# A change to a kernel

A Trainium2 kernel in raw Bass. Each change is traced through the code before it is run; then its result is given, and at the end why.

## The inputs

From the reference program:

~~~python
kernel_name = 'mk_decoder_preln_d4_seqx_r8_fec6e7'
~~~

The reference program's inputs, by name, type and shape:

~~~text
x: float32 [8, 256, 128]
ctx_1024: float32 [8, 512, 128]
mask_SxS2_bf1: bool [256, 512]
mask_BxS2_ik0: int32 [8, 512]
L0_attn_w_qkv: float32 [128, 3072]
L0_attn_w_out: float32 [1024, 128]
L0_attn_b_out: float32 [128]
L0_xattn_Wq: float32 [128, 128]
L0_xattn_bq: float32 [128]
L0_xattn_Wk: float32 [128, 128]
L0_xattn_bk: float32 [128]
L0_xattn_Wv: float32 [128, 128]
L0_xattn_bv: float32 [128]
L0_xattn_Wo: float32 [128, 128]
L0_xattn_bo: float32 [128]
L0_ffn_gate_w: float32 [8, 128]
L0_ffn_w13_weight: float32 [8, 512, 128]
L0_ffn_w2_weight: float32 [8, 128, 256]
L1_attn_Wq: float32 [128, 128]
L1_attn_bq: float32 [128]
L1_attn_Wk: float32 [128, 128]
L1_attn_bk: float32 [128]
L1_attn_Wv: float32 [128, 128]
L1_attn_bv: float32 [128]
L1_xattn_Wq: float32 [128, 128]
L1_xattn_bq: float32 [128]
L1_xattn_Wk: float32 [128, 128]
L1_xattn_bk: float32 [128]
L1_xattn_Wv: float32 [128, 128]
L1_xattn_bv: float32 [128]
L1_ffn_W_r: float32 [128, 128]
L1_ffn_W_k: float32 [128, 128]
L1_ffn_W_v: float32 [128, 128]
L1_ffn_mu_r: float32 [128]
L1_ffn_mu_k: float32 [128]
L2_attn_W_qkv: float32 [128, 384]
L2_attn_b_qkv: float32 [384]
L2_attn_W_proj: float32 [128, 128]
L2_attn_b_proj: float32 [128]
L2_xattn_Wq: float32 [128, 128]
L2_xattn_bq: float32 [128]
L2_xattn_Wk: float32 [128, 128]
L2_xattn_bk: float32 [128]
L2_xattn_Wv: float32 [128, 128]
L2_xattn_bv: float32 [128]
L2_xattn_Wo: float32 [128, 128]
L2_xattn_bo: float32 [128]
L2_ffn_clip_x: float32 [1]
L2_ffn_clip_down: float32 [1]
L2_ffn_w_gate: float32 [352, 128]
L2_ffn_w_up: float32 [352, 128]
L2_ffn_w_down: float32 [128, 352]
L3_attn_W_q: float32 [128, 128]
L3_attn_b_q: float32 [128]
L3_attn_W_k: float32 [128, 128]
L3_attn_b_k: float32 [128]
L3_attn_W_v: float32 [128, 128]
L3_attn_b_v: float32 [128]
L3_attn_W_o: float32 [128, 128]
L3_attn_b_o: float32 [128]
L3_xattn_Wq: float32 [128, 128]
L3_xattn_Wk: float32 [128, 128]
L3_xattn_Wv: float32 [128, 128]
L3_xattn_Wo: float32 [128, 128]
L3_xattn_Wg: float32 [128, 128]
L3_xattn_bg: float32 [128]
L3_ffn_qweights: int32 [6, 128, 128]
L3_ffn_scales: float32 [6, 128, 8]
L3_ffn_biases: float32 [6, 128]
L3_ffn_lora_a: float32 [6, 32, 128]
L3_ffn_lora_b: float32 [6, 128, 32]
L3_ffn_ln_gamma: float32 [3, 128]
L3_ffn_ln_beta: float32 [3, 128]
~~~

## The kernel

This version passes the check below. Parts that the changes do not touch are left out, as marked.

~~~python
from contextlib import ExitStack
import numpy as np
import concourse.bass as bass
from concourse import mybir
F32 = mybir.dt.float32
BF16 = mybir.dt.bfloat16
U8 = mybir.dt.uint8
I32 = mybir.dt.int32
ALU = mybir.AluOpType
ACT = mybir.ActivationFunctionType
X = mybir.AxisListType.X
ENG = mybir.EngineType
P = 128
B, S, SC, D = 8, 256, 512, 128
T = B * S
TC = B * SC
NT = 512
H, DH = 16, 8
# ... lines 19 to 34 left out
XI = XH * XDH
NE, NI = 8, 256
QI = 352
QB = (128, 128, QI - 256)
# ... lines 39 to 41 left out
    def __init__(self, ctx, nc, name):
        self.sem = ctx.enter_context(nc.semaphore(name))
        self.base = 0
    def at(self, n):
        return n + self.base
    def advance(self, n):
        self.base += n
class Signals(dict):
    def __init__(self, ctx, nc):
        self.ctx, self.nc = ctx, nc
# ... lines 52 to 54 left out
    def advance(self, **counts):
        for name, n in counts.items():
            self[name].advance(n)
class Core:
    pass
def setup(nc, ctx, io):
    c = Core()
    c.nc, c.io = nc, io
    def sb(name, shape, dt):
        return ctx.enter_context(nc.sbuf_tensor(name, shape, dt))
# ... lines 65 to 80 left out
    c.ps = ctx.enter_context(nc.psum_tensor("ps", [P, 8, NT], F32))
    c.sig = Signals(ctx, nc)
    c.q_scratch = nc.dram_tensor("q_scratch", [P, NPROD, T], BF16).ap()
    c.k_scratch = nc.dram_tensor("k_scratch", [P, NPROD, TC], BF16).ap()
    return c
ATT_W = 3 * P + P + 4 + P + P + 1
C_IDENT, C_EPS = 0, P
# ... lines 88 to 90 left out
C_MAGIC = C_SUM + 32
# ... lines 92 to 95 left out
SU = 64
# ... lines 97 to 100 left out
    def __init__(self, c, start=0):
        self.c, self.at = c, start
# ... lines 103 to 125 left out
def keep_clock(c, pe, n, bank=7, width=NT):
    for _ in range(n):
        pe.matmul(c.ps[:, bank, 0:width], c.ident_b[:, :], c.mask_b[:, 0:width], start=True, stop=True, skip_group_check=True)
def norm_variance(c, pe, square, out):
    for j in range(4):
        mm = c_matmul(pe, out[:, j:j + 1], square[:, j * P:(j + 1) * P], c.mean_w[:, 0:1])
# ... lines 132 to 134 left out
        mm = pe.transpose(out[:, j * P:(j + 1) * P], rstd[:, j:j + 1].to_broadcast([P, P]), c.ident[:, :])
# ... lines 136 to 139 left out
    def __init__(self, c, cv, mean=(0, 1, 2, 3), var=(6, 7, 6, 7), spread=(0, 1, 2, 3), padded=None, begun=False):
        self.c, self.padded = c, padded
        self.centred, self.square = cv.f32(4, NT), cv.f32(4, NT)
        self.std, self.rstd = c.small[:, 0:16], c.small[:, 16:32]
        self.mean_at, self.var_at, self.spread_at = AFTER_COMBINE if begun else mean, var, spread
        self.begun = begun
# ... lines 146 to 162 left out
    def preload(self, act):
        c = self.c
        act.activation(c.small[:, NT:NT + 1], c.consts[:, C_EPS:C_EPS + 1], ACT.Sqrt)
    def squares(self, act, t):
        g = self.c.sig
        act.wait_ge(g["ln_centred"].sem, g["ln_centred"].at(t + 1))
        act.activation(self.square[:, t, :], self.centred[:, t, :], ACT.Square).then_inc(g["ln_square"].sem, 1)
    def deviation(self, act, t):
        c, g = self.c, self.c.sig
        act.wait_ge(g["ln_var"].sem, g["ln_var"].at(t + 1))
        act.activation(self.std[:, 4 * t:4 * t + 4], c.ps[:, self.var_at[t], 0:4], ACT.Sqrt,
                       bias=c.consts[:, C_EPS:C_EPS + 1]).then_inc(g["ln_std"].sem, 1)
    def centre(self, dve, t):
        if not self.begun:
            self.begin_centre(dve, t)
# ... lines 178 to 194 left out
    def advance(self):
        self.c.sig.advance(ln_mean=4, ln_centred=4, ln_square=4, ln_var=4, ln_std=4, ln_rstd=4, ln_spread=4, ln_scaled=4)
def norm_pe(norm, pe, follow=None, arrive=None, idle_bank=None):
# ... lines 198 to 216 left out
def norm_act(norm, act, follow=None):
    norm.preload(act)
    for t in range(4):
        norm.squares(act, t)
        if t:
            norm.deviation(act, t - 1)
    if follow:
        follow(0)
    norm.deviation(act, 3)
    if follow:
        for t in range(1, 4):
            follow(t)
# ... lines 229 to 240 left out
    norm = Norm(c, Carver(c), padded=padded)
# ... lines 242 to 252 left out
class FirstLoads:
    def __init__(self, c):
        cv = Carver(c, ARENA_W - B * S - MASK_W // 4)
        self.kmask = cv.f32(B * S)[0:PAIRS, :].bitcast(I32)
        self.masks = cv.f32(MASK_W // 4).bitcast(U8)
# ... lines 258 to 260 left out
    norm = Norm(c, Carver(c))
# ... lines 262 to 272 left out
            sp.wait_ge(g["made"].sem, g["made"].at(4))
# ... lines 274 to 300 left out
                pool.memset(c.q_stack[i][:, :, :], 1.0).then_inc(g["made"].sem, 1)
                pool.memset(c.k_stack[i][:, :, :], 1.0).then_inc(g["made"].sem, 1)
            pool.wait_ge(g["cleared"].sem, g["cleared"].at(2))
            for i in range(2):
                pool.memset(c.v_pad[i][:, :, :, DH:DH + 1], 1.0).then_inc(g["made"].sem, 1)
    norm.advance()
    g.advance(x_in0=16, x_in1=16, x_in2=16, x_in3=16, consts_in=16, mean_made=1, cleared=2, made=6)
# ... lines 308 to 310 left out
    pool.tensor_scalar(c.mask_b[:, :], first.masks, -1.0, -NEG, ALU.add, ALU.mult).then_inc(g["made"].sem, 1)
    pool.tensor_scalar(c.kmask_b[:, :], first.kmask, 0.0, NEG, ALU.is_equal, ALU.mult).then_inc(g["made"].sem, 1)
def linear_attention(c):
    nc, g, ps = c.nc, c.sig, c.ps
    cv = Carver(c)
    NB = XI // P
    kexp = [cv.f32(NB, S) for _ in range(2)]
    w = cv.f32(4 * XI + 1)
    wq, wk = w[:, 0:XI], w[:, XI:2 * XI]
# ... lines 320 to 326 left out
    through = cv.f32(NB, P)
# ... lines 328 to 347 left out
    with nc.Block() as block:
# ... lines 349 to 361 left out
            pe.wait_ge(g["weights_in"].sem, g["weights_in"].at(16))
# ... lines 363 to 430 left out
                        mm.then_inc(g["through"].sem, 1)
# ... lines 432 to 442 left out
        def _(act):
            def step(it, par, front, back):
# ... lines 445 to 458 left out
                if front:
                    for u in range(4):
                        act.wait_ge(g["k_max"].sem, g["k_max"].at(s * 4 + u + 1))
                        for j in range(2):
                            blk = 2 * u + j
                            mm = act.activation(kexp[par][:, blk, :], ps[:, u % 2, j * S:(j + 1) * S], ACT.Exp,
                                                bias=kmax[par][:, blk:blk + 1], accum_out=ksum[par][:, blk:blk + 1])
# ... lines 466 to 468 left out
                        act.wait_ge(g["through"].sem, g["through"].at(b * 2 + u + 1))
# ... lines 470 to 480 left out
        def _(dve):
            def step(it, par, front, back):
# ... lines 483 to 499 left out
                def q_sum(t):
                    dve.wait_ge(g["q_exp"].sem, g["q_exp"].at(s * 2 + t + 1))
                    dve.tensor_reduce(qsum[t], heads(qtok[par][:, t, :]), X, ALU.add).then_inc(g["q_sum"].sem, 1)
# ... lines 503 to 505 left out
                    dve.reciprocal(qrec[t], qsum[t]).then_inc(g["q_recip"].sem, 1)
                if back:
# ... lines 508 to 510 left out
                    dve.reciprocal(krec, ksum[prv]).then_inc(g["k_recip"].sem, 1)
# ... lines 512 to 536 left out
    g.advance(weights_in=16, cleared=1, loaded=96, made=2)
# ... lines 538 to 543 left out
W_BV, W_BQ, W_BK, W_BO = 3 * P, 4 * P, 4 * P + 1, 4 * P + 2
# ... lines 545 to 560 left out
def load_weights(c, eng, slot, name):
    src = c.io[name]
    eng.dma_start(c.att_w[slot][:, 0:src.shape[1]], src).then_inc(c.sig[f"loaded{slot}"].sem, 16)
# ... lines 564 to 567 left out
def store_parts(c, eng, which, nk, t0, t1, sem):
    qpart, kpart = split_parts(c, nk)
    part, scratch, step = (qpart, c.q_scratch, 2 * S) if which == "q" else (kpart, c.k_scratch, 2 * nk)
    at = slice(t0 * step, t1 * step)
    for r, a, count in PRODUCTS:
        if which == "q":
            src = part[:, a, at].unsqueeze(1).to_broadcast([P, count, (t1 - t0) * step])
        else:
# ... lines 576 to 584 stand in the diff
    nc, g, ps = c.nc, c.sig, c.ps
    w = c.att_w[slot]
# ... lines 587 to 590 left out
    norm = Norm(c, Carver(c, A_REST), var=(4, 4, 4, 4), spread=(2, 3, 2, 3), begun=begun)
# ... lines 592 to 613 left out
    def sync(sp):
        load_weights(c, sp, slot, name)
# ... lines 616 to 622 left out
        sp.wait_ge(g["parts"].sem, g["parts"].at(first))
# ... lines 624 to 628 left out
    def tensor(pe):
# ... lines 630 to 636 left out
        def unit(x, u):
            n = units.index((x, u))
            if n == 0:
                pe.wait_ge(g[f"loaded{slot}"].sem, g[f"loaded{slot}"].at(16))
# ... lines 641 to 686 left out
        keep_clock(c, pe, PARTS_WAIT, bank=bank_of(kind, n))
    def scalar(act):
        def second(n):
            x, u = units[n]
            part = qpart if x == "q" else kpart
            act.wait_ge(g["rest"].sem, g["rest"].at(n + 1))
            act.activation(part[:, 1, u * NT:(u + 1) * NT], rest[:, n % 4, :], ACT.Identity).then_inc(g["part1"].sem, 1)
        def unit(x, u):
            n = units.index((x, u))
            part, bias = (qpart, W_BQ) if x == "q" else (kpart, W_BK)
            act.wait_ge(g["qk_proj"].sem, g["qk_proj"].at(n + 1))
            act.activation(part[:, 0, u * NT:(u + 1) * NT], ps[:, bank_of("rest", n), :], ACT.Identity,
                           bias=w[:, bias:bias + 1]).then_inc(g["part0"].sem, 1)
# ... lines 700 to 729 left out
    def vector(dve):
        bv = w[:, W_BV:W_BV + P].unsqueeze(1)
        def subtract(x, u):
            n = units.index((x, u))
            part, bias = (qpart, W_BQ) if x == "q" else (kpart, W_BK)
            if n >= 4:
                dve.wait_ge(g["parts"].sem, g["parts"].at(n - 3))
# ... lines 737 to 739 left out
        def values(u):
# ... lines 741 to 775 left out
    def gpsimd(pool):
        for n, (x, u) in enumerate(units):
            part, s = qpart if x == "q" else kpart, slice(u * NT, (u + 1) * NT)
            pool.wait_ge(g["part1"].sem, g["part1"].at(n + 1))
            pool.tensor_tensor(part[:, 2, s], rest[:, n % 4, :], part[:, 1, s], ALU.subtract).then_inc(g["parts"].sem, 1)
    def advance():
        norm.advance()
        n = len(units)
        g.advance(qk_proj=n, v_proj=nv, part0=n, rest=n, part1=n, parts=n, v_kept=nv, stored_first=2 * STORES)
        g[f"loaded{slot}"].advance(16)
        if from_ctx:
            g.advance(**{f"ctx_in{t}": 16 for t in TS})
        if gated:
            g.advance(gate_in=4, gate_out=4)
    return Program(sync, tensor, scalar, vector, gpsimd, advance, len(units), nv, norm)
def load_stacks(c, sp, par, hf, q_at, k_at, nk, key_mask_at=None):
    sem = c.sig[f"stacked{par}{hf}"].sem
    prs = slice(HALF * hf, HALF * hf + HALF)
    for e in range(2):
        for stack, scratch, at, m in ((c.q_stack, c.q_scratch, q_at, S), (c.k_stack, c.k_scratch, k_at, nk)):
# ... lines 796 to 800 left out
class AttendBuffers:
    def __init__(self, c, wide):
        sm = c.small
        self.summed = fold(c.arena[:, A_SUMMED:A_V], (GROUPS, T))
        self.vt = fold(c.arena[:, A_V:A_REST], (TC // P, P))
        cv = Carver(c, A_REST)
        self.probs = [cv.f32(2 * NT if wide else NT) for _ in range(8)]
        self.maxrow = [c.max_rows[:, i * S:i * S + S] for i in range(2)]
        self.junk = [sm[:, at:at + NT // 2].bitcast(BF16) for at in (352, 656)]
        self.mx = [fold(sm[:, 32 * i:32 * i + 32], (2, 2, 2, HALF)) for i in range(2)]
        self.m3 = [fold(sm[:, 64 + 48 * i:64 + 48 * i + 48], (2, 2, HALF, 3)) for i in range(2)]
        self.nm = [fold(sm[:, 160 + 32 * i:192 + 32 * i], (2, 2, 2, HALF)) for i in range(2)]
        self.parts = [fold(sm[:, 288 + 32 * i:320 + 32 * i].bitcast(BF16), (2, 2, 2, 2, HALF)) for i in range(2)]
        self.ones = sm[:, 640:640 + HALF]
        if wide:
            self.maxrow = [c.max_rows[:, i * S:i * S + S] for i in range(GROUPS)]
            self.mx, self.nm = ([fold(sm[:, at + 32 * i:at + 32 * i + 32], (GROUPS, 2, 2, 2)) for i in range(2)] for at in (0, 160))
            self.parts = [fold(sm[:, 288 + 32 * i:320 + 32 * i].bitcast(BF16), (GROUPS, 2, 2, 2, 2)) for i in range(2)]
def attend_steps(nc, engine, body, unrolled=False):
# ... lines 820 to 830 left out
def attend_transfers(c, buf, sp, nk, key_mask, made):
# ... lines 832 to 845 left out
    early = nk == S
    if early:
        place(0, 0)
    sp.wait_ge(g["parts"].sem, g["parts"].at(made.parts))
# ... lines 850 to 871 left out
def attend_split(c, buf, dve, s, hf, par):
    g = c.sig
    n = buf.nm[par][:, hf, :, :, :].rearrange("p e t r -> p t e r")
    part = buf.parts[par][:, hf, :, :, :, :]
# ... lines 876 to 907 left out
        mm = pe.transpose(turned_max(c, hf)[:, t * P:(t + 1) * P],
                          buf.parts[par][:, hf, t, :, :, :].rearrange("p e a r -> p (e a r)"), c.ident_b[:, :])
    mm.then_inc(g["turned"].sem, 1)
# ... lines 911 to 913 left out
    act.wait_ge(g["turned"].sem, g["turned"].at(s * 2 + hf + 1))
# ... lines 915 to 972 left out
    part = buf.parts[par][:, q, :, :, :, :]
# ... lines 974 to 1007 left out
        mm = pe.transpose(wide_turned(c, q)[:, t * P:(t + 1) * P],
                          buf.parts[par][:, q, t, :, :, :].rearrange("p e a r -> p (e a r)"), c.ident_b[:, :])
    mm.then_inc(g["turned"].sem, 1)
# ... lines 1011 to 1013 left out
    act.wait_ge(g["turned"].sem, g["turned"].at(s * GROUPS + q + 1))
# ... lines 1015 to 1018 left out
    nc, g, ps = c.nc, c.sig, c.ps
# ... lines 1020 to 1023 left out
    scale = DH ** -0.5
# ... lines 1025 to 1119 left out
        act.wait_ge(g["parts"].sem, g["parts"].at(made.parts))
# ... lines 1121 to 1150 left out
    def vector(dve):
        def step(s):
            par = s % 2
            for n in range(NSCORE):
                i, t = n // 2, n % 2
                q, e, r = i // 4, i % 2, i // 2 % 2
                out = buf.mx[par][:, q, e, t, r:r + 1]
                dve.wait_ge(g["scores"].sem, g["scores"].at(s * NSCORE + n + 1))
                if masked:
                    dve.tensor_tensor_reduce(buf.junk[t], ps[:, t, :], c.mask_b[:, M_X + t * SC:M_X + (t + 1) * SC], 1.0, FLOOR,
                                             op0=ALU.add, op1=ALU.max, accum_out=out).then_inc(g["maxed"].sem, 1)
                else:
                    dve.tensor_reduce(out, ps[:, t, :], X, ALU.max).then_inc(g["maxed"].sem, 1)
                if n % 8 == 7:
                    dve.wait_ge(g["maxed"].sem, g["maxed"].at(s * NSCORE + n + 1))
                    dve.tensor_scalar(buf.nm[par][:, q, :, :, :], buf.mx[par][:, q, :, :, :], FLOOR, -1.0, ALU.max, ALU.mult)\
                       .then_inc(g["row_max"].sem, 1)
        for s in range(B):
            step(s)
    def advance():
        if masked:
            g["half_masked"].advance(2 * H * B)
        attend_advance(c, NSCORE, LOADS, GROUPS)
    return Program(sync, tensor, scalar, vector, gpsimd, advance)
def attend_advance(c, nscore, loads, turns=2):
    c.sig.advance(row_max=turns * B, cleared=int(turns > 2), scores=nscore * B, stored_q=STORES, stored_k1=STORES, stored_k2=STORES, stored_k3=STORES, maxed=nscore * B, negmax=turns * B, turned=turns * B, turned_out=turns * B,
                  logits=H * B, probs=H * B, summed=GROUPS * B, summed_out0=2 * B, summed_out1=2 * B, v_padded=B, max_rounded=turns * B,
                  **{f"max_placed{q}": 32 * B for q in range(turns)},
                  **{f"stacked{i}{j}": 16 * loads * B // 2 for i in range(2) for j in range(2)})
def attend_short(c, key_mask, made, gated=False):
    nc, g, ps = c.nc, c.sig, c.ps
# ... lines 1182 to 1185 left out
    scale = DH ** -0.5
# ... lines 1187 to 1326 left out
    def advance():
        g["over_blocks"].advance(4 * B)
        g["masked"].advance(H * B)
        attend_advance(c, NSCORE, LOADS)
# ... lines 1331 to 1333 left out
def shift_attention(c, slot, name):
    nc, g, ps = c.nc, c.sig, c.ps
    w = c.att_w[slot]
    W_OUT, BIAS = 3 * P, 4 * P
# ... lines 1338 to 1346 left out
    norm = Norm(c, Carver(c, norm_at))
    sm = c.small
    top, total, part = (fold(sm[:, 64 * i:64 * i + 64], (2, SU // 2)) for i in (1, 2, 3))
    NU = S // SU
    SB, ZB = 4, 6
    scale = DH ** -0.5
# ... lines 1353 to 1365 left out
        at = PAD + SU * u - 2 * o
# ... lines 1367 to 1373 left out
    with nc.Block() as block:
# ... lines 1375 to 1492 left out
        def _(act):
            def keep(t):
                if t == 0:
                    act.wait_ge(g[f"loaded{slot}"].sem, g[f"loaded{slot}"].at(16))
                for n in range(3):
# ... lines 1498 to 1500 left out
                    act.activation(out, ps[:, 4 + m % 2, :].rearrange("p (b s) -> p b s", b=2), ACT.Identity,
                                   bias=w[:, BIAS + n:BIAS + n + 1]).then_inc(g["qkv_kept"].sem, 1)
            norm_act(norm, act, keep)
            act.activation(c.small[:, 648:649], c.consts[:, C_EPS:C_EPS + 1], ACT.Exp)
            for u in range(NU):
                act.wait_ge(g["less_max"].sem, g["less_max"].at(u + 1))
                e = soft[u % 2][:, 0:1 + 2 * npairs(u), :]
                act.activation(e, e, ACT.Exp, scale=scale).then_inc(g["probs"].sem, 1)
        @block.vector
        def _(dve):
# ... lines 1511 to 1519 left out
            def less_max(u):
# ... lines 1521 to 1523 left out
                dve.tensor_reduce(top, sc.rearrange("p h o n -> p h n o"), X, ALU.max).then_inc(g["max_raw"].sem, 1)
# ... lines 1525 to 1530 left out
            def divide(u):
# ... lines 1532 to 1535 left out
                dve.tensor_reduce(tot, e.rearrange("p o m -> p m o"), X, ALU.add).then_inc(g["summed"].sem, 1)
                dve.wait_ge(g["summed"].sem, g["summed"].at(u + 1))
                dve.reciprocal(rec, tot).then_inc(g["recip"].sem, 1)
# ... lines 1539 to 1586 left out
    norm.advance()
    g.advance(cleared=3, picks=4, qkv_kept=12, qkv_proj=12, scores=NU, pool_products=pool_products[-1],
# ... lines 1589 to 1595 stand in the diff
    cv = Carver(c, A_V)
    num, out, recip = cv.f32(NTI, NT), cv.f32(NTI, NT), cv.f32(S)
# ... lines 1598 to 1605 left out
    def tensor(pe):
# ... lines 1607 to 1623 left out
        for h in range(2):
            for t in TS:
                r = slice(32 * t, 32 * t + 32)
# ... lines 1627 to 1636 left out
        begin_mean(pe, NTI - 1)
    def scalar(act):
# ... lines 1639 to 1644 stand in the diff
            dve.wait_ge(g["out_proj"].sem, g["out_proj"].at(t + 1))
            xt = c.xT[:, t * NT:(t + 1) * NT]
# ... lines 1647 to 1649 left out
        if guard:
            dve.tensor_scalar(recip, ps[:, 0, 0:S], 1e-30, None, ALU.max).then_inc(g["den_fixed"].sem, 1)
            dve.wait_ge(g["den_fixed"].sem, g["den_fixed"].at(1))
# ... lines 1653 to 1658 stand in the diff
            dve.tensor_tensor(out[:, t, :], ps[:, SPREAD[t], :], num[:, t, :], ALU.mult).then_inc(g["quotient"].sem, 1)
            if t:
# ... lines 1661 to 1666 left out
    def gpsimd(pool):
        if gated:
# ... lines 1669 to 1671 left out
    def advance():
        g.advance(den=1, den_recip=1, num=NTI, num_kept=NTI, den_spread=NTI, quotient=NTI, out_proj=NTI, added=NTI)
        if gated:
            g.advance(num_gated=NTI)
        if guard:
            g.advance(den_fixed=1)
    return Program(None, tensor, scalar, vector, gpsimd, advance)
TURN_COLS = 5 + 2 * B
class TurnedWeights:
    def __init__(self, c):
        cv = Carver(c, ARENA_W - 2 * B * P)
        self.turned = cv.f32(2, B, P)
        cv = Carver(c, ARENA_W - 2 * B * P - 4 * B * P - 5 * P)
        self.table = cv.f32(2, B, P)
        self.other = cv.f32(2, B, P)
        self.raw = cv.f32(5, P)
        self.cols = c.small[:, 704:704 + TURN_COLS]
        self.bias = [c.small[:, 736 + B * i:736 + B * i + B] for i in range(4)]
# ... lines 1690 to 1694 left out
def turn_product(c, pool, n):
# ... lines 1696 to 1699 left out
    pool.tensor_tensor(tw.turned[:, n, :, :], raw, tw.table[:, 0, :, :], ALU.mult).then_inc(g["turn_made"].sem, 1)
    pool.tensor_tensor(tw.bias[n], col, tw.cols[:, 5:5 + B], ALU.mult).then_inc(g["turn_made"].sem, 1)
def turn_swapped(c, pool, n):
# ... lines 1703 to 1705 left out
    pool.tensor_tensor(tw.bias[2 + n], col, tw.cols[:, 5 + B:5 + 2 * B], ALU.mult).then_inc(g["turn_made"].sem, 1)
def turn_sum(c, pool, n):
    g, tw = c.sig, TurnedWeights(c)
    pool.wait_ge(g["turn_made"].sem, g["turn_made"].at(8))
    pool.tensor_tensor(tw.turned[:, n, :, :], tw.turned[:, n, :, :], tw.other[:, n, :, :], ALU.add).then_inc(g["turn_made"].sem, 1)
    pool.tensor_tensor(tw.bias[n], tw.bias[n], tw.bias[2 + n], ALU.add).then_inc(g["turn_made"].sem, 1)
def batch_attention(c):
    nc, g, ps = c.nc, c.sig, c.ps
# ... lines 1714 to 1723 left out
    norm = Norm(c, Carver(c, norm_at))
    sm = c.small
    top, total, part = (sm[:, 64 * i:64 * i + 64] for i in (1, 2, 3))
    NU = S // SU
    SB, OB = 4, 6
    scale = 1.0 / np.sqrt(DH)
    ADDED = 2
    def products(eng, u, p):
        at = slice(SU * u, SU * (u + 1))
# ... lines 1733 to 1919 left out
    g.advance(turn_in=48, turn_made=12, cleared=2, qkv_kept=20, qkv_proj=12, scores=NU,
              pool_products=NU * (NP - 1), dve_products=NU, weighted=2 * NU * NP, added=ADDED * NU, less_max=NU, normed=NU,
              spread=2 * NU, residual=NU, out_proj=NU, probs=NU, max_raw=NU, summed=2 * NU, recip=NU)
def wide_head_attention(c, slot):
    nc, g, ps = c.nc, c.sig, c.ps
# ... lines 1925 to 1997 left out
                        mm.then_inc(g["turned"].sem, 1)
# ... lines 1999 to 2030 left out
                        act.wait_ge(g["turned"].sem, g["turned"].at(b * 2 + t + 1))
# ... lines 2032 to 2069 left out
    g.advance(staged=B, q_proj=B, k_proj=B, v_proj=B, q_kept=B, k_kept=B, v_kept=B, normed=2 * B, turned=2 * B,
              turned_out=2 * B, probs=2 * B, scores=2 * B, residual=B, summed=B, max_raw=2 * B, maxed=2 * B, recip=2 * B,
              src_in0=16 * B // 2, src_in1=16 * B // 2)
    g[f"loaded{slot}"].advance(16)
NTI = T // NT
def tiles(nc, engine, body):
    body(0)
    with nc.Fori(1, NTI, 1, engines=[engine]) as t:
        body(t)
LAG = 17
# ... lines 2080 to 2092 left out
def experts(c):
# ... lines 2094 to 2100 left out
    early = Carver(c, (LAG - 1) * NT)
# ... lines 2102 to 2118 left out
    def slot(u):
# ... lines 2120 to 2126 left out
    def tensor(pe):
# ... lines 2128 to 2163 left out
        def down(u):
            t, n = u // U, u % U
            pe.wait_ge(g["act_made"].sem, g["act_made"].at(u + 1))
            if n == 0 and t >= 2:
                pe.wait_ge(g["residual"].sem, g["residual"].at(t - 1))
            pe.matmul(ps[:, 6 + t % 2, :], w2[:, n * P:(n + 1) * P], slot(u), start=(n == 0), stop=(n == U - 1),
                      skip_group_check=True).then_inc(g["down"].sem, 1)
# ... lines 2171 to 2181 left out
    def scalar(act):
        def silu(u):
            act.wait_ge(g["gate"].sem, g["gate"].at(u + 1))
            if u >= RING_UNITS:
                act.wait_ge(g["down"].sem, g["down"].at(u - RING_UNITS + 1))
            act.activation(slot(u), ps[:, 2 + u % 2, :], ACT.Silu).then_inc(g["silu"].sem, 1)
        def keep_share(p):
            act.wait_ge(g["share_in"].sem, g["share_in"].at(p + 1))
            if p >= 2:
                act.wait_ge(g["act_made"].sem, g["act_made"].at(2 * p - 2))
            act.activation(share_e[p % 2], ps[:, p % 2, :], ACT.Identity).then_inc(g["share_out"].sem, 1)
        norm_act(norm, act)
        act.activation(c.small[:, NT:NT + 1], c.consts[:, C_EPS:C_EPS + 1], ACT.Exp)
        act.wait_ge(g["maxed"].sem, g["maxed"].at(1))
        act.activation(e, lg, ACT.Exp).then_inc(g["probs"].sem, 1)
        for u in range(N + LAG):
            v = u - LAG
            if u < N:
                silu(u)
            if v >= -SPREAD_LEAD and (v + SPREAD_LEAD) % 2 == 0 and v + SPREAD_LEAD < N:
                keep_share((v + SPREAD_LEAD) // 2)
    def vector(dve):
        made, done = [0], [0]
        def link(mm):
            made[0] += 1
            mm.then_inc(g["route_chain"].sem, 1)
            dve.wait_ge(g["route_chain"].sem, g["route_chain"].at(made[0]))
        def wide(v, n=NE):
            return v.to_broadcast([P, TT, n])
        def gated():
# ... lines 2212 to 2290 left out
    def advance():
        norm.advance()
        g.advance(weights_in=16, experts_in=16, late_in=32, scores=1, shares=1, shares_kept=2, turned=1, maxed=1, probs=1, made=3, compared=2 * 3 + 2 * (NE - 1),
                  route_chain=links[0], share_in=N // 2, share_out=N // 2, gate=N, up=N, silu=N, gated=N, act_made=N, down=N, residual=NTI)
    return Program(sync, tensor, scalar, vector, gpsimd, advance, norm=norm)
def token_shift_ffn(c):
# ... lines 2297 to 2309 left out
    with nc.Block() as block:
# ... lines 2311 to 2363 left out
        def _(pe):
# ... lines 2365 to 2371 left out
            def down(t):
                pe.wait_ge(g["k_square"].sem, g["k_square"].at(t + 1))
                pe.matmul(ps[:, t, :], w[:, 2 * P:3 * P], k2[:, t, :], start=True, stop=True).then_inc(g["down"].sem, 1)
# ... lines 2375 to 2396 left out
    g.advance(weights_in=16, cleared=1, shift_step=NTI, k_relu=NTI, k_square=NTI, mixed=2 * NTI, down=NTI, r_out=NTI,
              gated=NTI, k_proj=NTI, q_proj=NTI)
NL = 6
NB = NL // 2
LORA_W = (NL + NB) * P + NL + 2 * NB
class LoraWeights:
    def __init__(self, c, cv):
        self.c = c
        self.wT = fold(c.lora[:, 0:NL * P], (NL, P))
        self.up_shift = fold(c.lora[:, NL * P:(NL + NB) * P], (NB, P))
        self.cols = c.lora[:, (NL + NB) * P:LORA_W]
        self.qw, self.wf = cv.f32(NL * P), cv.f32(NL * P)
        self.qs, self.centring = cv.f32(NL * P // LG), cv.f32(P)
        self.lab, self.turned_up, self.up_b = cv.f32(2, NL * P), cv.f32(NB, LR), cv.f32(NB, P)
# ... lines 2411 to 2424 left out
    def centre(self, dve):
        c, g = self.c, self.c.sig
        dve.tensor_tensor(self.centring, c.ident[:, :], c.mean_w[:, :], ALU.subtract).then_inc(g["centring"].sem, 1)
# ... lines 2428 to 2435 left out
    def keep_shift(self, act, bank):
        c, g = self.c, self.c.sig
        act.wait_ge(g["lora_centred"].sem, g["lora_centred"].at(1))
        act.activation(self.up_shift.rearrange("p a n -> p (a n)"), c.ps[:, bank, 0:NB * P], ACT.Identity).then_inc(g["lora_kept"].sem, 1)
        act.activation(self.up_b[0:LR, :, :].rearrange("p a n -> p (a n)"), c.ps[0:LR, bank + 1, 0:NB * P], ACT.Identity)\
           .then_inc(g["lora_kept"].sem, 1)
    def turn(self, pe, n, bank):
# ... lines 2443 to 2446 left out
        for i in (2 * n, 2 * n + 1):
            out = c.ps[:, bank, i % 2 * P:(i % 2 + 1) * P]
            w, up = slice(i * P, (i + 1) * P), i % 2 == 0
# ... lines 2450 to 2452 left out
    def keep(self, act, n, bank):
        c, g = self.c, self.c.sig
        act.wait_ge(g["lora_turned"].sem, g["lora_turned"].at(n + 1))
        act.activation(self.wT[:, 2 * n:2 * n + 2, :].rearrange("p a n -> p (a n)"), c.ps[:, bank, 0:2 * P], ACT.Identity)
    def advance(self):
        self.c.sig.advance(late_in=32, lora_in=48, dequant=2, centring=1, lora_centred=1, lora_kept=2, lora_turned=3)
def quantised_ffn(c):
# ... lines 2460 to 2462 left out
    QN = len(QB)
    U, N = QN, QN * NTI
    h = cv.f32(QN, T)
    cv.at = A_REST + S
    w, wr = cv.f32(3, QN * P), cv.f32(3, QN * P)
    wq, wT = cv.bf16(3, QN * P), cv.bf16(3, QN * P)
    xr = cv.f32(T)
    xq = cv.bf16(T)
    hq = cv.bf16(QN, T)
    clip = cv.f32(2)
    sm = c.small
    wmax, wscale, wrec = sm[:, 40:47], sm[:, 48:55], sm[:, 56:63]
    sig, amax = sm[:, 64:66], sm[:, 68:71]
    top, scale, rec = sm[:, 72:74], sm[:, 74:76], sm[:, 76:78]
    up_scale, down_scale = sm[:, 80:86], sm[:, 86:87]
    hmax = sm[:, 88:88 + NTI + 1]
    lora = LoraWeights(c, cv)
    magic = c.consts[:, C_MAGIC:C_MAGIC + 1]
    made = [0]
    def unit(v, u):
# ... lines 2483 to 2497 stand in the diff
            pe.wait_ge(g["x_max"].sem, g["x_max"].at(n))
            for k in range(n):
                mm = pe.transpose(ps[:, 7, k * P:(k + 1) * P], amax[:, col + k:col + k + 1].to_broadcast([P, P]), c.ident[:, :])
            mm.then_inc(g["max_turned"].sem, 1)
        def gate_up(u):
# ... lines 2503 to 2508 left out
            pe.matmul(ps[:, n, :], wT[:, 0, n * P:(n + 1) * P], x, start=True, stop=True).then_inc(g["gate"].sem, 1)
            if t:
                pe.wait_ge(g["gated"].sem, g["gated"].at(u - U + 1))
            pe.matmul(ps[:, U + n, :], wT[:, 1, n * P:(n + 1) * P], x, start=True, stop=True).then_inc(g["up"].sem, 1)
        def down(t):
            for n in range(U):
                if n:
                    pe.wait_ge(g["quantised"].sem, g["quantised"].at(NTI + (U - 1) * t + n))
                else:
                    pe.wait_ge(g["h_topped"].sem, g["h_topped"].at(t + 1))
# ... lines 2519 to 2574 stand in the diff
            silu(u)
        lora.keep_shift(act, 6)
        act.wait_ge(g["scaled"].sem, g["scaled"].at(2))
        for u in range(N):
            act.activation(unit(h, u), unit(h, u), ACT.Identity, scale=rec[:, 1:2], bias=magic).then_inc(g["rounded"].sem, 1)
# ... lines 2580 to 2602 stand in the diff
               .then_inc(g["lifted"].sem, 1)
        def top_x(t):
            dve.wait_ge(g["lifted"].sem, g["lifted"].at(t + 1))
            dve.tensor_scalar(norm.tile(xq, t), norm.tile(xq, t), 127.0, None, ALU.min).then_inc(g["quantised"].sem, 1)
        def gated(u):
# ... lines 2608 to 2610 left out
            dve.scalar_tensor_tensor(unit(h, u), ps[:, n, :], up_scale[:, n:n + 1], unit(h, u), ALU.mult, ALU.mult)\
               .then_inc(g["gated"].sem, 1)
        def tile_max(col, t, n0, n1):
            dve.wait_ge(g["gated"].sem, g["gated"].at(U * t + n1))
            dve.tensor_reduce(hmax[:, col:col + 1], h[:, n0:n1, t * NT:(t + 1) * NT], mybir.AxisListType.XY, ALU.max, apply_absolute_value=True)\
# ... lines 2616 to 2622 left out
        def residual(t):
            dve.wait_ge(g["down"].sem, g["down"].at(t + 1))
# ... lines 2625 to 2641 stand in the diff
                norm.invert(dve, t + 2)
            norm.scale(dve, t)
            if t == 0:
                dve.wait_ge(g["ln_scaled"].sem, g["ln_scaled"].at(1))
# ... lines 2646 to 2657 stand in the diff
        top_x(1)
        for u in range(N):
# ... lines 2660 to 2662 left out
            gated(u)
            if u % U == 0 and u:
                tile_max(u // U - 1, u // U - 1, 0, U)
            if u == N - 1:
                tile_max(NTI - 1, NTI - 1, 0, U - 1)
# ... lines 2668 to 2674 stand in the diff
                lift(t * U + n)
                if n > 1:
# ... lines 2677 to 2682 left out
    def gpsimd(pool):
        for i in range(3):
            pool.wait_ge(g["w_rounded"].sem, g["w_rounded"].at(i + 1))
            pool.tensor_scalar(part(wr, i), part(wr, i), MAGIC - 128.0, MAGIC + 127.0, ALU.max, ALU.min).then_inc(g["made"].sem, 1)
            pool.wait_ge(g["made"].sem, g["made"].at(i + 1))
            pool.tensor_scalar(part(wq, i), part(wr, i), MAGIC, None, ALU.subtract).then_inc(g["w_quant"].sem, 1)
        lora.dequantise(pool)
        for t in range(NTI):
            pool.wait_ge(g["lifted"].sem, g["lifted"].at(NTI + t * U + 1))
            pool.tensor_scalar(unit(hq, t * U), unit(hq, t * U), 127.0, None, ALU.min).then_inc(g["h_topped"].sem, 1)
# ... lines 2693 to 2702 stand in the diff
    norm = Norm(c, cv, begun=True)
    y, z, act_out = cv.f32(4, NT), cv.f32(4, NT), cv.f32(4, NT)
    wT, up_shift = fold(c.lora[:, 0:NL * P], (NL, P)), fold(c.lora[:, NL * P:(NL + NB) * P], (NB, P))
    cols = c.lora[:, (NL + NB) * P:LORA_W]
# ... lines 2707 to 2717 left out
    def tensor(pe):
        def up(blk, t):
# ... lines 2720 to 2723 left out
            for ch in range(4):
                mm = c_matmul(pe, ps[:, t, ch * P:(ch + 1) * P], c.xn[:, t * NT + ch * P:t * NT + (ch + 1) * P], wT[:, 2 * blk, :])
# ... lines 2726 to 2731 left out
        def down(blk, t):
            pe.wait_ge(g["silu"].sem, g["silu"].at(NTI * blk + t + 1))
            pe.matmul(ps[:, t, :], wT[:, 2 * blk + 1, :], act_out[:, t, :], start=True, stop=True).then_inc(g["down"].sem, 1)
        norm_pe(norm, pe, follow=lambda t: up(0, t))
# ... lines 2736 to 2746 left out
    def scalar(act):
        norm_act(norm, act)
        for blk in range(NB):
            n = NTI * blk
            for t in TS:
                act.wait_ge(g["y_kept"].sem, g["y_kept"].at(n + t + 1))
                for ch in range(4):
                    mm = act.activation(chunk(act_out, t, ch), chunk(y, t, ch), ACT.Square, accum_out=ssq[:, 4 * t + ch:4 * t + ch + 1])
                mm.then_inc(g["ln_square"].sem, 1)
                if t % 2:
                    act.wait_ge(g["ln_square"].sem, g["ln_square"].at(NTI + n + t + 1))
                    act.activation(half(dev, t // 2), half(ssq, t // 2), ACT.Sqrt, bias=c.consts[:, C_EPS:C_EPS + 1],
                                   scale=1.0 / D).then_inc(g["ln_std"].sem, 1)
            act.activation(c.small[:, NT:NT + 1], c.consts[:, C_EPS:C_EPS + 1], ACT.Gelu)
            for t in TS:
                act.wait_ge(g["z_turned"].sem, g["z_turned"].at(n + t + 1))
                act.activation(act_out[:, t, :], ps[:, 4 + t, :], ACT.Gelu, scale=cols[:, NL + blk:NL + blk + 1],
                               bias=cols[:, NL + NB + blk:NL + NB + 1 + blk]).then_inc(g["silu"].sem, 1)
            if blk < NB - 1:
                norm.preload(act)
    def vector(dve):
# ... lines 2768 to 2771 left out
        def residual(blk, t):
            dve.wait_ge(g["down"].sem, g["down"].at(NTI * blk + t + 1))
# ... lines 2774 to 2781 left out
        for blk in range(NB):
            for i in range(2):
                dve.wait_ge(g["ln_std"].sem, g["ln_std"].at(NTI + 2 * blk + i + 1))
                dve.reciprocal(half(inv, i), half(dev, i)).then_inc(g["ln_rstd"].sem, 1)
# ... lines 2786 to 2796 left out
    def gpsimd(pool):
        for t in TS:
            pool.wait_ge(g["residual"].sem, g["residual"].at(NTI * (NB - 2) + t + 1))
            pool.tensor_tensor(norm.tile(c.xT, t), norm.tile(c.xT, t), norm.tile(c.xn, t), ALU.add).then_inc(g["summed"].sem, 1)
    def advance():
        norm.advance()
# ... lines 2803 to 2808 left out
def narrow_attention(c, slot, name, ctx_keys=0, mask=None, key_mask=False, begun=False, gated=False):
# ... lines 2810 to 2817 left out
    def scalar(act):
        made.scalar(act)
        attend.scalar(act)
    def vector(dve):
        made.vector(dve)
        attend.vector(dve)
# ... lines 2824 to 2826 left out
    def advance():
        made.advance()
        attend.advance()
    return Program(sync, tensor, scalar, vector, gpsimd, advance, norm=made.norm)
def run(c, stage):
    with c.nc.Block() as block:
# ... lines 2833 to 2844 left out
        @block.gpsimd
        def _(pool):
# ... lines 2847 to 2853 stand in the diff
    def scalar(act):
        end.scalar(act)
        follow.scalar(act)
    def vector(dve):
        end.vector(dve)
        follow.vector(dve)
    def gpsimd(pool):
        end.gpsimd(pool)
        follow.gpsimd(pool)
    def advance():
        end.advance()
        follow.advance()
    run(c, Program(follow.sync, tensor, scalar, vector, gpsimd, advance))
def decoder(nc, io):
    with ExitStack() as ctx:
# ... lines 2869 to 2881 left out
        combine_into(c, 1, narrow_attention(c, 0, "w_l3x", ctx_keys=S, key_mask=True, begun=True, gated=True))
        combine_into(c, 0, lora_ffn(c), guard=True, gated=True)
def turned(a):
# ... lines 2885 to 3006 left out
~~~

## The check

Each version is built for the chip and then run in the instruction-level simulator with its race detector on. The run must end, and the outputs must be finite and agree with the reference within bounds. A version can fail by a data race, a semaphore race, a deadlock, NaN or inf, wrong values, a read of memory that it has not written, or a refusal by the build. The simulator fills memory that was never written with NaN and refuses most reads of bytes that still belong to an earlier tile.

## Change 1, to the kernel above

~~~diff
--- before.py
+++ after.py
@@ -576,9 +576,9 @@
             src = part[:, 0:count, at]
         eng.dma_start(scratch[:, r:r + count, at], src).then_inc(sem, 16)
 class Program:
-    def __init__(self, sync, tensor, scalar, vector, gpsimd, advance, parts=0, values=0, norm=None):
+    def __init__(self, sync, tensor, scalar, vector, gpsimd, advance, parts=0, values=0, norm=None, early=None):
         self.sync, self.tensor, self.scalar, self.vector, self.gpsimd = sync, tensor, scalar, vector, gpsimd
-        self.advance, self.parts, self.values, self.norm = advance, parts, values, norm
+        self.advance, self.parts, self.values, self.norm, self.early = advance, parts, values, norm, early
 def gate_tiles(c):
     return Carver(c, A_GATE).f32(T // NT, NT)
 def project(c, slot, name, nk, from_ctx, key_mask, begun=False, gated=False):
@@ -1589,7 +1589,7 @@
               dve_products=dve_products[-1], weighted=weighted[NU], added=added[NU], less_max=NU, normed=NU, own_weighted=NU,
               own_spread=NU, spread=2 * NU, residual=NU, out_proj=NU, probs=NU, max_raw=NU, summed=NU, recip=NU)
     g[f"loaded{slot}"].advance(16)
-def combine(c, slot, norm, guard=False, gated=False):
+def combine(c, slot, norm, guard=False, gated=False, early=None):
     nc, g, ps = c.nc, c.sig, c.ps
     w = c.att_w[slot]
     summed = fold(c.arena[:, A_SUMMED:A_V], (GROUPS, T))
@@ -1639,6 +1639,8 @@
         for t in TS:
             act.wait_ge(g["num"].sem, g["num"].at(t + 1))
             act.activation(num[:, t, :], ps[:, 1 + t % 2, :], ACT.Identity).then_inc(g["num_kept"].sem, 1)
+        if early:
+            early.scalar(act)
     def vector(dve):
         ready = g["num_gated" if gated else "num_kept"]
         def add(t):
@@ -1653,6 +1655,8 @@
             dve.reciprocal(recip, recip).then_inc(g["den_recip"].sem, 1)
         else:
             dve.reciprocal(recip, ps[:, 0, 0:S]).then_inc(g["den_recip"].sem, 1)
+        if early:
+            early.vector(dve)
         for t in TS:
             dve.wait_ge(ready.sem, ready.at(t + 1))
             dve.wait_ge(g["den_spread"].sem, g["den_spread"].at(t + 1))
@@ -2483,15 +2487,38 @@
         return v[:, u % U, u // U * NT:(u // U + 1) * NT]
     def part(v, i):
         return v[:, i, :]
+    def turned_weights(i):
+        return ps[:, 4 + i, :].bitcast(BF16)[:, 0:QN * P]
     def sync(sp):
         sp.dma_start(w, c.io["w_quant"]).then_inc(g["weights_in"].sem, 16)
         sp.dma_start(clip, c.io["clips"]).then_inc(g["weights_in"].sem, 16)
         lora.load(sp)
+    def round_weights(act):
+        act.wait_ge(g["w_scaled"].sem, g["w_scaled"].at(1))
+        for i in range(2):
+            for a in range(QN):
+                s = slice(a * P, (a + 1) * P)
+                mm = act.activation(wr[:, i, s], w[:, i, s], ACT.Identity, scale=wrec[:, QN * i + a:QN * i + a + 1], bias=magic)
+            mm.then_inc(g["w_rounded"].sem, 1)
+        act.activation(part(wr, 2), part(w, 2), ACT.Identity, scale=wrec[:, 2 * NB:2 * NB + 1], bias=magic)\
+           .then_inc(g["w_rounded"].sem, 1)
+    def link(dve, mm):
+        made[0] += 1
+        mm.then_inc(g["quant_chain"].sem, 1)
+        dve.wait_ge(g["quant_chain"].sem, g["quant_chain"].at(made[0]))
+    def weight_scales(dve):
+        dve.wait_ge(g["weights_in"].sem, g["weights_in"].at(32))
+        for i in range(2):
+            dve.tensor_reduce(wmax[:, QN * i:QN * (i + 1)], part(w, i).rearrange("p (a n) -> p a n", a=QN), X, ALU.max,
+                              apply_absolute_value=True)
+        link(dve, dve.tensor_reduce(wmax[:, 2 * NB:2 * NB + 1], part(w, 2), X, ALU.max, apply_absolute_value=True))
+        link(dve, dve.tensor_scalar(wscale, wmax, 1.0 / 127, 1e-30, ALU.mult, ALU.max))
+        dve.reciprocal(wrec, wscale).then_inc(g["w_scaled"].sem, 1)
     def tensor(pe):
         def turn_weights_of(i):
             pe.wait_ge(g["w_quant"].sem, g["w_quant"].at(i + 1))
             for a in range(QN):
-                mm = pe.transpose(ps[:, 4 + i, :].bitcast(BF16)[:, a * P:(a + 1) * P], wq[:, i, a * P:(a + 1) * P],
+                mm = pe.transpose(turned_weights(i)[:, a * P:(a + 1) * P], wq[:, i, a * P:(a + 1) * P],
                                   c.ident_b[:, :])
             mm.then_inc(g["turned"].sem, 1)
         def spread_max(col, n):
@@ -2519,56 +2546,40 @@
                 mm = pe.matmul(ps[:, t, :], wT[:, 2, n * P:(n + 1) * P], unit(hq, t * U + n), start=(n == 0), stop=(n == U - 1))
             mm.then_inc(g["down"].sem, 1)
         norm_pe(norm, pe)
-        turn_weights_of(0)
-        turn_weights_of(1)
+        for i in range(3):
+            turn_weights_of(i)
         spread_max(0, 2)
-        turn_weights_of(2)
-        keep_clock(c, pe, 6, bank=0)
-        pe.wait_ge(g["weights_kept"].sem, g["weights_kept"].at(2))
+        keep_clock(c, pe, 5, bank=0)
+        pe.wait_ge(g["weights_kept"].sem, g["weights_kept"].at(3))
         for u in range(N):
             gate_up(u)
-        pe.wait_ge(g["w_down_kept"].sem, g["w_down_kept"].at(1))
         lora.turn_shift(pe, 6)
         pe.wait_ge(g["x_max"].sem, g["x_max"].at(3))
         pe.wait_ge(g["lora_kept"].sem, g["lora_kept"].at(2))
         pe.transpose(ps[:, 7, 0:P], amax[:, 2:3].to_broadcast([P, P]), c.ident[:, :]).then_inc(g["max_turned"].sem, 1)
         for t in range(NTI):
-            down(t)
             if t < NTI - 1:
                 lora.turn(pe, t, 4 + t)
+            down(t)
     def scalar(act):
-        def round_weights(i):
-            act.wait_ge(g["w_scaled"].sem, g["w_scaled"].at(1))
-            if i < 2:
-                for a in range(QN):
-                    s = slice(a * P, (a + 1) * P)
-                    mm = act.activation(wr[:, i, s], w[:, i, s], ACT.Identity, scale=wrec[:, QN * i + a:QN * i + a + 1], bias=magic)
-            else:
-                mm = act.activation(part(wr, 2), part(w, 2), ACT.Identity, scale=wrec[:, 2 * NB:2 * NB + 1], bias=magic)
-            mm.then_inc(g["w_rounded"].sem, 1)
         def round_x(t):
             act.activation(norm.tile(xr, t), norm.tile(c.xn, t), ACT.Identity, scale=rec[:, 0:1], bias=magic)\
                .then_inc(g["rounded"].sem, 1)
         def silu(u):
             act.wait_ge(g["gate"].sem, g["gate"].at(u + 1))
             act.activation(unit(h, u), ps[:, u % U, :], ACT.Silu, scale=up_scale[:, u % U:u % U + 1]).then_inc(g["silu"].sem, 1)
-        norm.preload(act)
-        for t in range(NTI):
-            norm.squares(act, t)
-            if t:
-                norm.deviation(act, t - 1)
-        round_weights(0)
-        norm.deviation(act, 3)
-        round_weights(1)
-        round_weights(2)
+        def keep_weights(i):
+            act.wait_ge(g["turned"].sem, g["turned"].at(i + 1))
+            act.activation(part(wT, i), turned_weights(i), ACT.Identity).then_inc(g["weights_kept"].sem, 1)
+        norm_act(norm, act)
         act.wait_ge(g["weights_in"].sem, g["weights_in"].at(32))
         act.activation(sig, clip, ACT.Sigmoid).then_inc(g["clip_sig"].sem, 1)
         act.activation(c.small[:, NT:NT + 1], c.consts[:, C_EPS:C_EPS + 1], ACT.Silu)
+        for i in range(3):
+            keep_weights(i)
         act.wait_ge(g["scaled"].sem, g["scaled"].at(1))
         round_x(0)
         round_x(1)
-        act.wait_ge(g["turned"].sem, g["turned"].at(3))
-        act.activation(part(wT, 2), ps[:, 6, :].bitcast(BF16)[:, 0:QN * P], ACT.Identity).then_inc(g["w_down_kept"].sem, 1)
         for u in range(N):
             if u in (0, U):
                 round_x(2 + u // U)
@@ -2580,23 +2591,11 @@
         for n in range(NB):
             lora.keep(act, n, 4 + n)
     def vector(dve):
-        def link(mm):
-            made[0] += 1
-            mm.then_inc(g["quant_chain"].sem, 1)
-            dve.wait_ge(g["quant_chain"].sem, g["quant_chain"].at(made[0]))
-        def weight_max(i):
-            if i < 2:
-                return dve.tensor_reduce(wmax[:, QN * i:QN * (i + 1)], part(w, i).rearrange("p (a n) -> p a n", a=QN), X, ALU.max,
-                                         apply_absolute_value=True)
-            return dve.tensor_reduce(wmax[:, 2 * NB:2 * NB + 1], part(w, 2), X, ALU.max, apply_absolute_value=True)
         def tensor_scale(i, n):
             dve.wait_ge(g["max_turned"].sem, g["max_turned"].at(i + 1))
-            link(dve.tensor_reduce(top[:, i:i + 1], ps[:, 7, 0:n * P], X, ALU.max))
-            link(dve.tensor_scalar(scale[:, i:i + 1], top[:, i:i + 1], sig[:, i:i + 1], 1.0 / 127, ALU.mult, ALU.mult))
+            link(dve, dve.tensor_reduce(top[:, i:i + 1], ps[:, 7, 0:n * P], X, ALU.max))
+            link(dve, dve.tensor_scalar(scale[:, i:i + 1], top[:, i:i + 1], sig[:, i:i + 1], 1.0 / 127, ALU.mult, ALU.mult))
             return dve.reciprocal(rec[:, i:i + 1], scale[:, i:i + 1])
-        def keep_weights(i):
-            dve.wait_ge(g["turned"].sem, g["turned"].at(i + 1))
-            dve.tensor_copy(part(wT, i), ps[:, 4 + i, :].bitcast(BF16)[:, 0:QN * P]).then_inc(g["weights_kept"].sem, 1)
         def lift_x(t):
             dve.wait_ge(g["rounded"].sem, g["rounded"].at(t + 1))
             dve.tensor_scalar(norm.tile(xq, t), norm.tile(xr, t), MAGIC - 128.0, MAGIC, ALU.max, ALU.subtract)\
@@ -2625,17 +2624,8 @@
             xt = norm.tile(c.xT, t)
             dve.scalar_tensor_tensor(xt, ps[:, t, :], down_scale, xt, ALU.mult, ALU.add).then_inc(g["residual"].sem, 1)
         lora.centre(dve)
-        for t in range(3):
-            norm.centre(dve, t)
-        dve.wait_ge(g["weights_in"].sem, g["weights_in"].at(32))
-        weight_max(0)
         norm.invert(dve, 0)
-        norm.centre(dve, 3)
         norm.invert(dve, 1)
-        weight_max(1)
-        link(weight_max(2))
-        link(dve.tensor_scalar(wscale, wmax, 1.0 / 127, 1e-30, ALU.mult, ALU.max))
-        dve.reciprocal(wrec, wscale).then_inc(g["w_scaled"].sem, 1)
         dve.wait_ge(g["ln_centred"].sem, g["ln_centred"].at(4))
         for t in range(NTI):
             if t < 2:
@@ -2646,12 +2636,10 @@
                 dve.tensor_reduce(amax[:, 0:1], norm.tile(c.xn, 0), X, ALU.max, apply_absolute_value=True).then_inc(g["x_max"].sem, 1)
         dve.wait_ge(g["ln_scaled"].sem, g["ln_scaled"].at(4))
         dve.tensor_reduce(amax[:, 1:2], c.xn[:, NT:], X, ALU.max, apply_absolute_value=True).then_inc(g["x_max"].sem, 1)
-        keep_weights(0)
-        keep_weights(1)
         dve.wait_ge(g["clip_sig"].sem, g["clip_sig"].at(1))
         tensor_scale(0, 2).then_inc(g["scaled"].sem, 1)
         dve.wait_ge(g["w_scaled"].sem, g["w_scaled"].at(1))
-        link(dve.tensor_scalar(up_scale, wscale[:, 0:6], scale[:, 0:1], None, ALU.mult))
+        link(dve, dve.tensor_scalar(up_scale, wscale[:, 0:6], scale[:, 0:1], None, ALU.mult))
         lift_x(0)
         top_x(0)
         lift_x(1)
@@ -2668,7 +2656,7 @@
                 tile_max(NTI, NTI - 1, U - 1, U)
         dve.wait_ge(g["h_max"].sem, g["h_max"].at(NTI + 1))
         dve.tensor_reduce(amax[:, 2:3], hmax, X, ALU.max).then_inc(g["x_max"].sem, 1)
-        link(tensor_scale(1, 1))
+        link(dve, tensor_scale(1, 1))
         dve.tensor_scalar(down_scale, wscale[:, 6:7], scale[:, 1:2], None, ALU.mult).then_inc(g["scaled"].sem, 1)
         for t in range(NTI):
             for n in range(U):
@@ -2693,10 +2681,10 @@
     def advance():
         norm.advance()
         lora.advance()
-        g.advance(quant_chain=made[0], weights_in=32, w_scaled=1, w_rounded=3, made=3, w_quant=3, turned=3, weights_kept=2, w_down_kept=1,
+        g.advance(quant_chain=made[0], weights_in=32, w_scaled=1, w_rounded=3, made=3, w_quant=3, turned=3, weights_kept=3,
                   clip_sig=1, x_max=3, max_turned=2, scaled=2, rounded=NTI + N, lifted=NTI + N, quantised=NTI + (U - 1) * NTI,
                   gate=N, up=N, silu=N, gated=N, h_max=NTI + 1, h_topped=NTI, down=NTI, residual=NTI)
-    return Program(sync, tensor, scalar, vector, gpsimd, advance, norm=norm)
+    return Program(sync, tensor, scalar, vector, gpsimd, advance, norm=norm, early=Program(None, None, round_weights, weight_scales, None, None))
 def lora_ffn(c):
     nc, g, ps = c.nc, c.sig, c.ps
     cv = Carver(c)
@@ -2847,7 +2835,7 @@
             stage.gpsimd(pool)
     stage.advance()
 def combine_into(c, slot, follow, **how):
-    end = combine(c, slot, follow.norm, **how)
+    end = combine(c, slot, follow.norm, early=follow.early, **how)
     def tensor(pe):
         end.tensor(pe)
         follow.tensor(pe)
~~~

### Trace

1. Hunks in order.
- `Program` gains the field `early`, default None.
- `combine` gains `early`; `early.scalar(act)` follows the `num_kept` copies; `early.vector(dve)` follows the `den_recip` reciprocal.
- `quantised_ffn`: helper `turned_weights(i)` (bank 4+i as bf16); `round_weights`, `link`, `weight_scales` move to stage level (w, wr, wmax, wscale, wrec; weights_in, w_scaled, w_rounded, quant_chain).
- Tensor: three weight transposes precede `spread_max(0, 2)`; `weights_kept` waited at 3; `w_down_kept` wait removed; `lora.turn(pe, t, 4 + t)` now precedes `down(t)`.
- Scalar: `norm_act` replaces the hand-written loop; `keep_weights(0..2)` moves from VectorE to ScalarE.
- Vector: four `norm.centre` calls, weight maxima and `keep_weights` removed.
- `advance`: weights_kept=3, w_down_kept dropped; `early` program returned.
- `combine_into` passes `follow.early`.

2. Is `Norm` begun? The line building `norm` lies in 2460 to 2462, left out. The printed `centre` reads `if not self.begun: self.begin_centre(dve, t)`; anything after it is left out. `combine` calls `begin_mean(pe, NTI - 1)` and receives `follow.norm`; the return line already had `norm=norm`, which only `combine_into` and composition use among printed lines. `lora_ffn` builds `Norm(c, cv, begun=True)`. If the norm is begun, `combine` posts ln_centred and the printed part of `centre` does nothing. The diff prints `turned_weights` right after `part`, and no hunk touches the construction, so begun status is unchanged. The printed lines show no hang.

3. Early vector work. `weight_scales` waits weights_in at 32: two DMAs of 16 each from `sync`, which is `follow.sync` in the same block and issues them without a printed wait. Both are needed for 32, so the count is unambiguous. Bases advance only after `run`, so `at()` values agree. wmax columns: i=0 gives 0:3, i=1 gives 3:6, `2 * NB` = 6 gives 6:7; wmax is sm[40:47], seven wide. The first two reduces carry no increment; the link on the third precedes the read of wmax, as in the old order where `link(weight_max(2))` covered earlier reduces on the strict-FIFO queue. `made` counts: two links in `weight_scales` (traced first through `end.vector`), then later ones; `advance` reads `made[0]` afterwards. If the block traces each body once, the total matches.

4. Are sm[40:63] free during `combine`? Earlier users are attention buffers `mx[1]` at sm[32:64], written and read in the previous block. Norm uses sm[0:32], `preload` sm[512]. `combine`'s printed buffers are in the arena. No overlap is shown within the block.

5. Arena overlap for wr, now written during `combine`. `cv.at = A_REST + S`; w starts there, wr follows at +1152 words. `combine` carves from A_V: num 2048 words, out 2048, recip 256. A_V:A_REST is folded (32, 128) = 4096 words, so recip is A_REST to A_REST+256 = A_REST+S. w and wr start above it. With `gated`, gate tiles sit at A_GATE, whose value is left out, as is whether this call is gated; the printed `combine_into` call with gated=True has another follower. Norm's centred and square location is left out; w's DMA was already early. Old order wrote wr during `deviation`, while centred was still being read by `norm.scale`, so wr is disjoint from centred. Old `round_weights(0)` ran after squares(3) but before ln_var(3) was awaited, when square[3] was still read; full disjointness from square[0..2] is suggested by the sequential carver.

6. Deadlock from early work? ScalarE: four `num_kept` copies, then wait w_scaled. VectorE: reciprocal, `weight_scales`, then waits on num_kept. w_scaled depends only on the DMA and den, which come from TensorE's start. TensorE's `num` t+2 needs num_kept t, posted before the ScalarE wait. TensorE may need den_recip, posted before `weight_scales`. GpSimd waits w_rounded 1..3 after `end.gpsimd`. round_weights posts 3: i=0, i=1, final. No cycle.

7. `turn_weights_of(2)` into bank 6 now comes straight after bank 5. AFTER_COMBINE banks are left out. `norm_pe` ends with spreads, which require rstd, hence `deviation` having read var banks; spread(3) needs invert(3), which needs deviation(3). So var banks are released. Spread banks are read by `norm.scale` possibly later. In the old code bank 6 was written after `spread_max(0, 2)`, which waits x_max at 2, posted after ln_scaled 4; that order is now gone for bank 6. Banks 4 and 5 never had it. Default spread is (0,1,2,3), and `keep_clock` bank 0 comes after `spread_max`. If the line building `norm`, which is left out, placed a spread in bank 6, this would be a conflict. `lora_ffn`'s follow writes banks t=0..3 during the norm with begun=True, after xn tile t is ready, which fits spread t in bank t. Mean banks are consumed by centring before squares. `combine`'s banks are finished before centre(3), which follows add(3). This remains the unclosed risk, without printed evidence.

8. ScalarE `keep_weights(i)`: waits turned i+1, reads bf16 from bank 4+i, 384 elements, writes wT bf16. The Trainium skill, "PSUM — Partial Sum Buffer", allows ScalarE reads of any dtype at element alignment. While ScalarE reads bank 4, TensorE writes 5, 6, 7: different banks. VectorE reads bank 7 and spread banks meanwhile. gate_up uses banks 0..5; TensorE waits weights_kept at 3 first, covering banks 4, 5 and wT. `turn_shift(pe, 6)` writes 6 and 7: bank 6 is covered by weights_kept 3 in place of w_down_kept; bank 7's reader `tensor_scale(0)` precedes `quantised`, as before.

9. Deadlock in ScalarE order: `norm_act`, Sigmoid, keep_weights, wait scaled 1. turned needs w_quant and `norm_pe` only. scaled 1 needs clip_sig (posted earlier) and max_turned (after three transposes, needing x_max 2). No cycle. xr writes by round_x are unaffected.

10. `lora.turn(t)` before `down(t)`. t=0 writes bank 4, t=1 bank 5, t=2 bank 6; t=3 none. Old order had `down(0)` first, waiting h_topped. Bank 4 and 5 last readers are `gated(N-2)`, `gated(N-1)`. TensorE waits x_max at 3 before the loop; that reduce follows h_max 5, whose `tile_max` waits gated at U·3+3 = 12 = N. Closed. Bank 6's reader `keep_shift` is covered by `lora_kept` at 2, which also covers up_b. Waits inside `turn` (2443 to 2446) are left out. One may be on dequant: `lora.dequantise(pool)` precedes the h_topped loop on GpSimd; formerly h_topped came after it, and advance lists dequant=2, waited for inside `turn` or `turn_shift`. No cycle arises, as dequantise precedes h_topped. `lora.keep` reads bank 4+n after the rounding loop, while `down` writes banks 0..3.

11. Forecast. No printed line yields a fault. The riskiest new access is the transpose into bank 6 before x_max 2, covered for variance reads by the chain inside `norm_pe`, and afterwards by `weights_kept` at 3; the unseen norm banks and the removed `centre` calls are residual risks. The version is expected to pass.

Verdict before the run: it passes the check (chance of passing: 66 in 100).

### Result

The version passed the check. It also gave the right result on a Trainium2 chip.

## Why change 1 passed

A near version failed with a data race:

~~~text
PsumBankConflict: PSUM bank conflict (core 0): Activation READ(ps) and the earlier PE WRITE(ps) both use PSUM bank 4, partitions 0-31, and nothing orders them: the earlier instruction is PE instruction #5190 and engine Activation is only synchronized with PE instructions through #5184.
Prior Instruction I-11015 :  PE Matmult out=[dt.bfloat16@ps_set+4864:[[8192, 128], [1, 128]]] in=[dt.bfloat16@ident_b_set:[[128, 128], [1, 128]], dt.bfloat16@arena_set+30720:[[53248, 128], [1, 128]]] start_tensor_calc=True stop_tensor_calc=True is_transpose=True tile_size=(128, 128) tile_position=(0, 0)  update:S[turned]++1
[cut]
~~~

From that version to this one:

~~~diff
--- before.py
+++ after.py
@@ -2489,6 +2489,5 @@
         return v[:, i, :]
     def turned_weights(i):
-        at = S * (i // 2)
-        return ps[:, 4 + i % 2, at:at + S].bitcast(BF16)[:, 0:QN * P]
+        return ps[:, 4 + i, :].bitcast(BF16)[:, 0:QN * P]
     def sync(sp):
         sp.dma_start(w, c.io["w_quant"]).then_inc(g["weights_in"].sem, 16)
~~~

The riskiest place is the new `keep_weights(i)` on ScalarE. It waits only for `turned` at i + 1, so its read for i = 0 may run while TensorE still issues the transposes for i = 1 and 2. The line that keeps this right is `return ps[:, 4 + i, :].bitcast(BF16)[:, 0:QN * P]`: banks 4, 5 and 6, one per matrix.

The near version used `ps[:, 4 + i % 2, at:at + S]` with `at = S * (i // 2)`, which puts i = 2 in bank 4, in the slice of fp32 columns 256 to 512, of which the 384 bf16 values fill 256 to 448. The message's write starts at `ps_set+4864`. Bank 4 starts at bf16 element 4096; 512 more for `at` and 256 for a = 2 give 4864. This is the last transpose of i = 2, which carries `S[turned]++1`. ScalarE is synchronized through #5184, six before #5190, which, at three transposes per matrix, is the last transpose of i = 0. The reader is `keep_weights(0)`: `keep_weights(1)` reads bank 5, and `keep_weights(2)` waits for `turned` at 3, which #5190 posts.

The two accesses touch disjoint columns. The deciding rule is from the Trainium skill, "PSUM — Partial Sum Buffer": two engines on one bank and quadrant collide even at different addresses. The message agrees. Later, `weights_kept` at 3 orders these reads before `gate_up` reuses banks 4 and 5 and `turn_shift` reuses bank 6.

The trace in hindsight. Step 8 decided it: each matrix has its own bank, and `weights_kept` at 3 guards reuse. Step 1 is false in "`keep_weights(0..2)` moves from VectorE": VectorE ran only `keep_weights(0)` and `keep_weights(1)`; the third copy was already on ScalarE, under `w_down_kept`.

Several steps rested on left-out lines: 2 (whether `norm` is begun), 4 and 5 (`combine`'s buffers, A_GATE), 6 (`combine`'s TensorE waits), 7 (the norm banks), 8 (`gate_up`'s wait on `quantised`) and 10 (waits inside `turn`). The pass settles the open doubts for this version: removing the `centre` calls caused no hang, and the early transpose into bank 6 raised no conflict.

To carry over. When a loop of TensorE writes into PSUM is drained by another engine that waits on one count per item, compute each item's bank and check that no later item writes the bank being read unless TensorE first waits for that read; disjoint columns in one bank and quadrant are no protection.
